# Macaron block: expert feed-forward, causal linear attention, expert feed-forward

A Trainium2 kernel in raw Bass, and a series of changes to it. Each change is traced through the code, then its result is given.

The kernel runs `ffn(0)`, a causal linear attention over `B` sequences, and `ffn(1)`. Its bank views fix `NI` at 32 and `NE` at 64, so `NS` is 32 and `QSL` is 8. In each `ffn`, `scan`, `table`, `slots`, `spread` and `match` on DVE and `differences`, `look_up` and `token_rows` on PE work out which token fills each expert slot. Then 32 chunks of two experts each run as a software pipeline: Pool gathers rows into `GAT`, PE runs `xb_turn`, `hidden`, `expert_out` and `merge`, ACT runs `copy_xbT` and `silu`, and DVE runs `gate`, `weigh` and `add_second`. The eight PSUM banks are reused between these stages, and only counted semaphores order the engines.

## The inputs

The reference program's inputs, by name, type and shape:

~~~text
L0_attn_x: float32 [8, 512, 128]
L0_attn_W_qkv: float32 [128, 384]
L0_attn_b_qkv: float32 [384]
L0_attn_W_out: float32 [128, 128]
L0_attn_b_out: float32 [128]
L0_ffn_gate_w: float32 [64, 128]
L0_ffn_gate_b: float32 [64]
L0_ffn_w1: float32 [64, 88, 128]
L0_ffn_w2: float32 [64, 128, 88]
L0_ffn_w3: float32 [64, 88, 128]
L0_ffn_ws1: float32 [176, 128]
L0_ffn_ws2: float32 [128, 176]
L0_ffn_ws3: float32 [176, 128]
~~~

## The kernel

This version passes the check below. Parts that the changes do not touch are left out, as marked.

~~~python
from contextlib import ExitStack
import concourse.bass as bass
from concourse import mybir
ALU = mybir.AluOpType
ACT = mybir.ActivationFunctionType
AX = mybir.AxisListType.X
F32 = mybir.dt.float32
BF16 = mybir.dt.bfloat16
I32 = mybir.dt.int32
P = 128
TOPK = 6
CAP = 64
LN_EPS = 1e-5
FEAT_EPS = 1e-4
DEN_EPS = 1e-6
HEADS = 16
CHUNK = 32
def macaron_kernel(nc, x, w_qkv, b_qkv, w_out, b_out, gate_wT, gate_b, w1T, w2T, w3T, ws1T, ws2T, ws3T, out):
    B, L, D = x.shape
    T = B * L
    NI = T // P
    NE = gate_wT.shape[1]
    I = w1T.shape[2]
    NS = NE * CAP // P
    E = D // HEADS
    VW = HEADS * (E + 1)
    HV = VW // 2
    GW = 4 * (E + 1)
    NQ = L // P
    NC = P // CHUNK
    RC = NI + 1
    RWD = D + NE
    RING = 15
    AHEAD = 11
    NQT = 4
    HE = NE // NQT
    QSL = NS // NQT
    NG = 4
    GI = NI // NG
    NSH = NI // 4
    EARLY = 2
    SPREAD, ROW_TURN, MATCH = (4, 10, 18), (5, 11, 19), (6, 11, 19)
    QS = float(E) ** -0.5
    STATES = (0, 1)
    AFTER = ((), (0, 1), (2,), (3,))
    ctx = ExitStack()
    with ctx:
        def sb(name, shape, dt=F32):
            return ctx.enter_context(nc.sbuf_tensor(name, shape, dt))
        def sem(name):
            return ctx.enter_context(nc.semaphore(name))
        rows_d = nc.dram_tensor("rows_d", (T, RWD), F32, kind="Internal").ap()
        planes_d = [nc.dram_tensor(f"planes{f}_d", (2 * T, D), F32, kind="Internal").ap() for f in range(2)]
        attn_d = nc.dram_tensor("attn_d", (T, D), F32, kind="Internal").ap()
        X = sb("X", [P, NI, D])
        A = sb("A", [P, NI, D])
        XT = sb("XT", [P, T])
# ... lines 58 to 63 left out
        ring = sb("ring", [P, 6 * P])
        ident = sb("ident", [P, P])
        before = sb("before", [P, P])
        causal = sb("causal", [P, CHUNK])
# ... lines 68 to 78 left out
        plane0 = sb("plane0", [P, NS])
        ones = sb("ones", [CAP, CAP])
        gate_s = sb("gate_s", [P, NE])
        gateb = sb("gateb", [P, NE])
# ... lines 83 to 91 left out
        top8 = sb("top8", [P, NI, 8])
        sl = sb("sl", [P, 2, NS])
        tok_i = sb("tok_i", [P, NS], I32)
        put_i = sb("put_i", [P, NS], I32)
        eps = sb("eps", [P, 1])
        zeros = sb("zeros", [P, 4 * D])
        PL = sb("PL", [P, NI * D])
        slot_ce = sb("slot_ce", [P, CAP, NE], BF16)
        bn = sb("bn", [P, NI, 6])
        mv = sb("mv", [P, NI, 2])
        A_flat = A[:, :, :].rearrange("p i d -> p (i d)")
        SC = Bb[:, 0:NI * NE].rearrange("p (i e) -> p i e", i=NI)
        G = Bb[:, NI * NE:2 * NI * NE].bitcast(BF16).rearrange("p (h c e) -> p h c e", h=NQT, c=CAP)
        GAT = A_flat[:, 0:RING * RWD].rearrange("p (s w) -> p s w", s=RING)
        DR = A_flat[:, RING * RWD:RING * RWD + NE * RC // 2].bitcast(BF16).rearrange("p (e r) -> p e r", e=NE)
        Y = Bb[:, 0:NS * D].rearrange("p (s d) -> p s d", s=NS)
        BI = Cb[:, 0:NI * (NE + 2)].rearrange("p (i e) -> p i e", i=NI)
        RP = Cb[:, NI * (NE + 2):2 * NI * (NE + 2)].rearrange("p (i e) -> p i e", i=NI)
        EX = Eb[:, :].rearrange("p (i e) -> p i e", i=NI)
        M = Bb[:, NI * NE + 2 * CAP * HE // 2:2 * NI * NE].bitcast(BF16).rearrange("p (e i) -> p e i", e=NE)
        CUM = Eb[:, NE * NI // 2:NE * NI].bitcast(BF16).rearrange("p (e i) -> p e i", e=NE)
        LE = top8[:, :, :].rearrange("p a b -> p (a b)").rearrange("p (s i) -> p s i", i=NI)
        ROWS = Eb[0:CAP, :].rearrange("p (s c) -> p s c", s=NS)
        SAME = Eb[CAP:P, :].rearrange("p (s c) -> p s c", s=NS)
        XBT = [ring[:, k * P:(k + 1) * P] for k in range(2)]
        o = 2 * P
        SG = [ring[0:I, o + k * P:o + (k + 1) * P] for k in range(2)]
        o += 2 * P
        GT = [ring[0:I, o + k * P:o + (k + 1) * P] for k in range(2)]
        SHE = [PL[0:I, 1024 * n:1024 * n + 512] for n in range(2 * EARLY)]
        H3E = [PL[0:I, 1024 * n + 512:1024 * n + 1024] for n in range(2 * EARLY)]
        SH = [Cb[0:I, 512 * k:512 * k + 512] for k in range(2)]
        HSL = [[Cb[0:I, 1024 + 512 * (2 * j + k):1536 + 512 * (2 * j + k)] for k in range(2)] for j in range(2)]
        def hs(g):
            n = g - NSH + EARLY
            return SHE[2 * n:2 * n + 2] if n >= 0 else HSL[g % 2]
        PR = A_flat[:, 0:4 * L]
        Q4 = A_flat[:, 4 * L:8 * L].rearrange("p (j t) -> p j t", j=4)
        VX = Bb[:, 0:NQ * NC * VW].rearrange("p (q h c f) -> p q h c f", q=NQ, h=HEADS, c=NC)
        o = NQ * NC * VW
        HTB, KT, QT = (Bb[:, o + k * L:o + (k + 1) * L] for k in range(3))
        SW = Cb[:, 0:NQ * NC * GW].rearrange("p (q c v) -> p q c v", q=NQ, c=NC)
        VN = Cb[:, o:o + NQ * VW].rearrange("p (q h f) -> p q h f", q=NQ, h=HEADS)
        EQ, RQ, AT, OO = (Eb[:, k * L:(k + 1) * L] for k in range(4))
        spare = w3s[:, :, :].rearrange("p e i -> p (e i)")
        QI, EK, RK = (spare[:, k * L:(k + 1) * L] for k in range(3))
        KN = spare[:, 4 * L + NQ * VW:4 * L + NQ * VW + NC * L].rearrange("p (c q k) -> p c q k", c=NC, q=NQ)
        AN = ring[:, 0:L].rearrange("p (c k) -> p c k", c=NC)
        bank = [ctx.enter_context(nc.psum_tensor(f"bank{k}", [P, 512], F32)) for k in range(4)]
        upper = ctx.enter_context(nc.psum_tensor("upper", [P, 4, 512], F32))
# ... lines 142 to 195 left out
        PRIMED = 1
# ... lines 197 to 230 left out
        HP = T // 2
        PLANES = (A_flat[:, 0:HP], A_flat[:, HP:T], PL[:, 0:HP], PL[:, HP:T])
        N_SMALL = 12
        SHARED = (1, 6)
        LOOK = (1, 6)
        EARLY_BANKS = ((6, 7), (0, 1))
        def shared_part(s):
            if NS <= s < NS + EARLY:
                return NSH - EARLY + s - NS, 2
            g, k = divmod(s - 8, 4)
            return (g, k) if 0 <= g < NSH - EARLY and k < 3 else None
        def early(g):
            return g >= NSH - EARLY
        def hidden_order(f, g, k):
            return f * 2 * NSH + (2 * (g - NSH + EARLY) if early(g) else 2 * (EARLY + g)) + k
        block = ctx.enter_context(nc.Block())
        def clear_planes(queue, f):
            for k in range(2):
                dst = planes_d[f][k * T:(k + 1) * T, :].rearrange("(p a i) d -> p a (i d)", p=P, i=4)
                queue.dma_start(dst, zeros[:, :].unsqueeze(1).broadcast_to([P, NI // 4, 4 * D])).then_inc(planes_zero, 16)
        @block.sync
        def _(sp):
            for g in range(NG):
                sp.dma_start(X[:, GI * g:GI * g + GI, :], x_blk[:, GI * g:GI * g + GI, :]).then_inc(part_in[g], 16)
            sp.dma_start(gate_s[:, :], gate_wT).then_inc(small_in, 16)
            sp.dma_start(gateb[:, :], gate_b.rearrange("(a e) -> a e", a=1).broadcast_to([P, NE])).then_inc(small_in, 16)
            sp.dma_start(ws1s[:, :], ws1T).then_inc(small_in, 16)
            sp.dma_start(ws3s[:, :], ws3T).then_inc(small_in, 16)
# ... lines 259 to 263 left out
            sp.dma_start(bq[:, 2:3], b_qkv[0:D].rearrange("(p a) -> p a", a=1)).then_inc(small_in, 16)
            sp.dma_start(bv[:, :], b_qkv[2 * D:3 * D].rearrange("(a e) -> a e", a=1).broadcast_to([P, D])).then_inc(small_in, 16)
            sp.dma_start(bo[:, :], b_out.rearrange("(a e) -> a e", a=1).broadcast_to([P, D])).then_inc(small_in, 16)
            def load_experts(h):
                ex = slice(HE * h, HE * h + HE)
                for dst, src in ((w1s, w1T), (w3s, w3T), (w2s, w2T)):
                    sp.dma_start(dst[:, ex, :], src[:, ex, :]).then_inc(w_in[h], 16)
# ... lines 271 to 316 left out
        def _(pool):
            made = [0]
            def then(ins):
                made[0] += 1
                ins.then_inc(const_step, 1)
                pool.wait_ge(const_step, made[0])
            def keep(t, op, base, pattern, per_partition, fill):
                then(pool.affine_select(out=t, in_=t, compare_op=op, fill=fill, base=base, pattern=pattern,
                                        channel_multiplier=per_partition))
            def count(t, base, pattern, per_partition):
                then(pool.iota(t, pattern=pattern, base=base, channel_multiplier=per_partition,
                               allow_small_or_imprecise_dtypes=True))
# ... lines 329 to 364 left out
            pool.iota(slot_ce[:, :, :], pattern=[[1, CAP], [0, NE]], base=0, channel_multiplier=0,
                      allow_small_or_imprecise_dtypes=True).then_inc(const_done, 1)
            for f in range(2):
                pool.wait_ge(small_in, 16 * N_SMALL)
# ... lines 369 to 392 left out
                for s in range(NS):
                    ahead = min(NS, s + AHEAD)
                    for t in range(fetched, ahead):
                        pool.wait_ge(tokens_ready, NQT * f + t // QSL + 1)
                        n = f * (NS // 8) + t // 8
                        if n:
# ... lines 399 to 407 left out
                    def block_diagonal(b):
                        pool.wait_ge(v_ready, b + 1)
                        pool.wait_ge(o_ps, PRIMED + b)
                        for c in range(NC):
                            pool.tensor_tensor(out=VX[:, :, :, c, :].rearrange("p q h f -> p (q h) f"),
                                               in0=VN.rearrange("p q h f -> p (q h) f"),
                                               in1=chm[:, c:c + 1].unsqueeze(2).broadcast_to([P, NQ * HEADS, E + 1]),
                                               op=ALU.mult).then_inc(vx_ready, 1)
# ... lines 416 to 418 left out
        def _(act):
            act.wait_ge(ident_ready, 1)
            def norm(n, token_order, exponentials=None):
                def copies(j):
                    for g in (2 * j, 2 * j + 1):
                        act.wait_ge(xT_ps, n * NSH + g + 1)
                        if token_order:
                            dst = XT[:, :].rearrange("d (p i) -> d i p", i=NI)[:, 4 * g:4 * g + 4, :]
                            src = bank[g % 2][:, :].rearrange("d (i p) -> d i p", i=4)
                        else:
                            dst, src = XT[:, 512 * g:512 * g + 512], bank[g % 2][:, :]
                        act.activation(dst, src, ACT.Copy).then_inc(xT_sb, 1)
                def normalise(j):
                    act.wait_ge(scale_ready, NG * n + j + 1)
                    for i in range(GI * j, GI * j + GI):
                        ins = act.activation(A[:, i, :], X[:, i, :], ACT.Identity, bias=st[:, 1, i:i + 1],
                                             scale=st[:, 4, i:i + 1])
                    ins.then_inc(normed[j], 1)
# ... lines 437 to 450 left out
            def ffn(f):
                def exponentials(g):
                    act.wait_ge(shifted, NG * f + g + 1)
                    for i in range(GI * g, GI * g + GI):
                        ins = act.activation(EX[:, i, :], bank[2 + g][:, (i % GI) * NE:(i % GI + 1) * NE], ACT.Exp,
                                             bias=st[:, 5, i:i + 1], accum_out=st[:, 6, i:i + 1])
                    ins.then_inc(exp_done, 1)
# ... lines 458 to 467 left out
                def copy_differences(h):
                    act.wait_ge(dr_ps, NQT * f + h + 1)
                    act.activation(DR[:, HE * h:HE * h + HE, 0:NI], bank[3 + h % 2][:, :].rearrange("p (e i) -> p e i", e=HE),
                                   ACT.Copy).then_inc(dr_sb, 1)
                for h in range(2):
                    copy_differences(h)
                def shared_silu(g, k):
                    n = hidden_order(f, g, k)
                    act.wait_ge(sh_ps, n + 1)
                    act.wait_ge(sh_gated, n - 1)
                    act.activation(SH[k], bank[SHARED[0]][0:I, :], ACT.Silu).then_inc(sh_silu, 1)
                def copy_xbT(s):
                    act.wait_ge(xbT_ps, f * NS + s + 1)
                    if s >= 2:
                        act.wait_ge(h_ps, f * NS + s - 1)
                    act.activation(XBT[s % 2], bank[(0, 5)[s % 2]][:, 0:P], ACT.Copy).then_inc(xbT_sb, 1)
                def silu(s):
                    act.wait_ge(h_ps, f * NS + s + 1)
                    if s >= 2:
                        act.wait_ge(gated, f * NS + s - 1)
                    act.activation(SG[s % 2], bank[2 + s % 2][0:I, 0:P], ACT.Silu).then_inc(silu_done, 1)
# ... lines 489 to 506 left out
            def slice_h(b):
                act.wait_ge(v_ps, PRIMED + b)
                act.activation(HTB, XT[:, bass.ds(b * L, L)], ACT.Copy).then_inc(hTb_sb, 1)
            def features(b):
                act.wait_ge(qT_ps, b + 1)
                act.wait_ge(q_ready, PRIMED + b)
                act.activation(EQ, bank[0][:, :], ACT.Exp, bias=bq[:, 2:3], scale=QS).then_inc(q_read, 1)
                act.activation(RQ, bank[0][:, :], ACT.Relu, bias=bq[:, 2:3], scale=QS).then_inc(q_read, 1)
                act.wait_ge(kT_ps, b + 1)
                act.wait_ge(k_ready, PRIMED + b)
                act.activation(EK, bank[1][:, :], ACT.Exp, bias=bq[:, 1:2]).then_inc(k_read, 1)
                act.activation(RK, bank[1][:, :], ACT.Relu, bias=bq[:, 1:2]).then_inc(k_read, 1)
            def split_q(b):
                act.wait_ge(q_ready, PRIMED + b + 1)
                act.wait_ge(sc_ps, PRIMED + 4 * b)
                for j in range(4):
                    act.activation(Q4[:, j, :], QT, ACT.Copy, scale=hm[:, j:j + 1]).then_inc(q4_ready, 1)
                act.wait_ge(o_ps, PRIMED + b)
                act.activation(QI, QT, ACT.Copy).then_inc(qi_ready, 1)
            def copy_kn(b):
                act.wait_ge(kn_ps, b + 1)
                act.wait_ge(kv_ps, PRIMED + NQ * b)
                for c in range(NC):
                    act.activation(KN[:, c, :, :].rearrange("p q k -> p (q k)"), bank[3][:, :], ACT.Copy,
                                   scale=upto[:, c:c + 1]).then_inc(kn_sb, 1)
            def copy_anT(b):
                act.wait_ge(anT_ps, PRIMED + b + 1)
                act.wait_ge(pr_ps, PRIMED + b)
                act.activation(AT, bank[3][:, :], ACT.Copy).then_inc(anT_sb, 1)
# ... lines 536 to 554 left out
            copy_kn(0)
            step(0, first=True)
            with act.Fori(0, B - 3) as i:
                step(i + 1)
            step(B - 2)
            step(B - 1, last=True)
            copy_anT(B - 1)
            ffn(1)
        @block.tensor
        def _(pe):
            pe.wait_ge(ident_ready, 1)
            def xT(n, g):
                pe.wait_ge(normed[g // 2], n + 1)
                if g >= 2:
                    pe.wait_ge(xT_sb, n * NSH + g - 1)
                for i in range(4 * g, 4 * g + 4):
                    ins = pe.transpose(bank[g % 2][:, (i % 4) * P:(i % 4 + 1) * P], A[:, i, :], ident[:, :])
                ins.then_inc(xT_ps, 1)
            def ffn(f):
                def logits(g):
                    pe.wait_ge(xT_sb, 2 * f * NSH + 2 * g + 2)
                    for i in range(8 * g, 8 * g + 8):
                        ins = pe.matmul(bank[2 + g][:, (i % 8) * NE:(i % 8 + 1) * NE], XT[:, i * P:(i + 1) * P],
                                        gate_s[:, :], start=True, stop=True)
                    ins.then_inc(logits_ps, 1)
                for g in range(NG):
# ... lines 581 to 588 left out
                def shared_hidden(g, k):
                    n = hidden_order(f, g, k)
                    if early(g):
                        if n % (2 * NSH) >= 2:
                            pe.wait_ge(sh_silu, n - 1)
                        banks = EARLY_BANKS[n % 2]
                    else:
                        pe.wait_ge(sh_gated, n)
                        if k == 0:
                            pe.wait_ge(z_added, f * NSH + g)
                            pe.wait_ge(same_ready, NQT * f + (2, 3, 3, 4, 4, 4)[g])
                        banks = SHARED
                    for w, bk in zip((ws1s, ws3s), banks):
                        ins = pe.matmul(bank[bk][0:I, :], w[:, k * I:(k + 1) * I], XT[:, 512 * g:512 * g + 512],
                                        start=True, stop=True)
                    ins.then_inc(sh_ps, 1)
                def shared_out(g):
                    n = f * NSH + g
                    if g == 0:
                        pe.wait_ge(tokens_ready, NQT * (f + 1))
                    pe.wait_ge(sh_gated, hidden_order(f, g, 1) + 1)
                    if n:
                        pe.wait_ge(z_added, n)
                    for i in range(4):
                        for k in range(2):
                            ins = pe.matmul(bank[SHARED[0]][:, i * D:(i + 1) * D], hs(g)[k][:, i * P:(i + 1) * P],
                                            ws2s[:, k, :], start=(k == 0), stop=(k == 1))
                    ins.then_inc(z_ps, 1)
                def differences(h):
                    ex = slice(HE * h, HE * h + HE)
                    pe.wait_ge(scanned, NQT * f + h + 1)
                    pe.matmul(bank[7][:, HE * h:HE * h + HE], before_b[:, :], CUM[:, ex, NI - 1], start=True, stop=True).then_inc(lo_ps, 1)
                    if h >= 2:
                        pe.wait_ge(dr_sb, NQT * f + h - 1)
                    bk = bank[3 + h % 2][:, :].rearrange("p (e i) -> p e i", e=HE)
                    pe.matmul(bk, step_b[:, :], CUM[:, ex, :], start=True, stop=False)
                    pe.matmul(bk, next_b[:, :], CUM[:, ex, NI - 1:NI].broadcast_to([P, HE, NI]), start=False, stop=True).then_inc(dr_ps, 1)
                def look_up(h):
                    pe.wait_ge(table_ready, NQT * f + h + 1)
                    pe.wait_ge(dr_sb, NQT * f + h + 1)
                    if h >= 2:
                        pe.wait_ge(tokens_ready, NQT * f + h - 1)
                    if h == 3:
                        pe.wait_ge(same_ready, NQT * f + 1)
                    for j in range(HE):
                        k, q = j % 2, j // 2
                        ins = pe.matmul(bank[LOOK[h % 2]][CAP * k:CAP * k + CAP, q * RC:(q + 1) * RC],
                                        G[:, h, :, j], DR[:, HE * h + j, :], start=True, stop=True)
                    ins.then_inc(look_ps, 1)
                for g in range(NSH - EARLY, NSH):
                    for k in range(2):
                        shared_hidden(g, k)
                pe.wait_ge(sh_silu, 2 * (f * NSH + EARLY))
                pe.wait_ge(cast_done, 1)
                for h in range(2):
                    differences(h)
                    look_up(h)
                if f:
                    pe.wait_ge(w3_in, 16)
                def xb_turn(s):
                    pe.wait_ge(gathered[s % 8], 16 * (f * (NS // 8) + s // 8 + 1))
                    if s >= 2:
                        pe.wait_ge(xbT_sb, f * NS + s - 1)
                    pe.transpose(bank[(0, 5)[s % 2]][:, 0:P], GAT[:, s % RING, 0:D], ident[:, :]).then_inc(xbT_ps, 1)
                def hidden(s):
                    if f == 0 and s % QSL == 0:
                        pe.wait_ge(w_in[s // QSL], 48)
                    pe.wait_ge(xbT_sb, f * NS + s + 1)
                    if s >= 2:
                        pe.wait_ge(gated, f * NS + s - 1)
                    for w, off in ((w1s, 0), (w3s, P)):
                        for k in range(2):
                            cols = slice(off + CAP * k, off + CAP * k + CAP)
                            ins = pe.matmul(bank[2 + s % 2][0:I, cols], w[:, 2 * s + k, :],
                                            XBT[s % 2][:, CAP * k:CAP * k + CAP], start=True, stop=True)
                    ins.then_inc(h_ps, 1)
                def token_rows(h):
                    pe.wait_ge(rows_set, NQT * f + h + 1)
                    if NQT * f + h:
                        pe.wait_ge(same_ready, NQT * f + h)
                    ss = slice(QSL * h, QSL * h + QSL)
                    pe.matmul(bank[LOOK[1]][CAP:P, :], ones[:, :], ROWS[:, ss, :].rearrange("p s c -> p (s c)"),
                              start=True, stop=True).then_inc(rows_ps, 1)
                def merge(s):
                    if s % QSL == 0:
                        pe.wait_ge(same_ready, NQT * f + s // QSL + 1)
                    pe.wait_ge(weighed, f * NS + s + 1)
                    pe.matmul(bank[(4, 7)[s % 2]][0:CAP, D:2 * D], SAME[:, s, :], Y[CAP:P, s, :], start=True, stop=True)\
                        .then_inc(merged, 1)
                def expert_out(s):
                    pe.wait_ge(gated, f * NS + s + 1)
                    if s >= 2:
                        pe.wait_ge(y_sb, f * NS + s - 1)
                    for k in range(2):
                        ins = pe.matmul(bank[(4, 7)[s % 2]][CAP * k:CAP * k + CAP, 0:D], GT[s % 2][:, CAP * k:CAP * k + CAP],
                                        w2s[:, 2 * s + k, :], start=True, stop=True)
                    ins.then_inc(y_ps, 1)
                for s in range(NS + 3):
                    if s < NS:
                        xb_turn(s)
                    if s >= 3:
                        merge(s - 3)
                    if 1 <= s <= NS:
                        hidden(s - 1)
                    if s == 2:
                        pe.wait_ge(dr_sb, NQT * (f + 1))
                    if 2 <= s < NS + 2:
                        expert_out(s - 2)
                    if s in ROW_TURN:
                        token_rows(1 + ROW_TURN.index(s))
                    if s == 0:
                        differences(2)
                        look_up(2)
                        token_rows(0)
                    elif s == 1:
                        differences(3)
                    elif s == 2:
                        look_up(3)
                    part = shared_part(s)
                    if part and part[1] < 2:
                        shared_hidden(*part)
                    elif part:
                        shared_out(part[0])
            ffn(0)
            for g in range(NSH):
                xT(1, g)
            pe.wait_ge(xT_sb, 2 * NSH)
            for s in (v_ps, sc_ps, kv_ps, o_ps):
                pe.sem_inc(s, PRIMED)
            def project(b):
                pe.wait_ge(hTb_sb, b + 1)
                if not (isinstance(b, int) and b == 0):
                    pe.wait_ge(kv_sb, PRIMED + NQ * (b - 1))
                    pe.wait_ge(q_read, 2 * b)
                    pe.wait_ge(v_ready, b)
                    pe.wait_ge(k_read, 2 * b)
                pe.matmul(bank[0][:, :], wqkv[:, 0:D], HTB, start=True, stop=True).then_inc(qT_ps, 1)
                pe.matmul(bank[1][:, :], wqkv[:, D:2 * D], HTB, start=True, stop=True).then_inc(kT_ps, 1)
                for q in range(NQ):
                    ins = pe.matmul(bank[2][:, q * D:(q + 1) * D], HTB[:, q * P:(q + 1) * P], wqkv[:, 2 * D:3 * D],
                                    start=True, stop=True)
                ins.then_inc(v_ps, 1)
            def turn_k(b):
                if not (isinstance(b, int) and b == 0):
                    pe.wait_ge(oo_ready, PRIMED + b - 1)
                pe.wait_ge(k_ready, PRIMED + b + 1)
                for q in range(NQ):
                    ins = pe.transpose(bank[3][:, q * P:(q + 1) * P], KT[:, q * P:(q + 1) * P], ident[:, :])
                ins.then_inc(kn_ps, 1)
            def turn_out(b):
                if not (isinstance(b, int) and b == B - 1):
                    pe.wait_ge(kn_sb, PRIMED + NC * (b + 2))
                pe.wait_ge(an_ready, PRIMED + b + 1)
                for c in range(NC):
                    ins = pe.transpose(bank[3][:, c * P:(c + 1) * P], AN[:, c, :], ident[:, :])
                ins.then_inc(anT_ps, 1)
            def project_out(b):
                pe.wait_ge(anT_sb, PRIMED + b + 1)
                for c in range(NC):
                    ins = pe.matmul(bank[3][:, c * D:(c + 1) * D], AT[:, c * P:(c + 1) * P], wout[:, :],
                                    start=True, stop=True)
                ins.then_inc(pr_ps, 1)
            def step(b):
# ... lines 752 to 755 left out
                for g in range(4):
                    rows = slice(32 * g, 32 * g + 32)
                    for q in range(NQ):
                        for c in range(NC):
                            t0 = q * P + c * CHUNK
                            ins = pe.matmul(bank[4 + g][CHUNK * c:CHUNK * c + CHUNK, q * P:(q + 1) * P]
                                            .rearrange("p (j t) -> p j t", j=4),
                                            KT[rows, t0:t0 + CHUNK], Q4[rows, :, t0:t0 + CHUNK],
                                            start=True, stop=True)
                    ins.then_inc(sc_ps, 1)
                    if g == 1:
# ... lines 767 to 770 left out
                    for q in AFTER[g]:
                        if q >= len(STATES):
                            pe.wait_ge(kv_sb, PRIMED + NQ * b + q + 1 - len(STATES))
                        for c in range(NC if q < NQ - 1 else NC - 1):
                            for j in range(4):
                                ins = pe.matmul(bank[STATES[q % len(STATES)]][32 * j:32 * j + 32, c * GW:(c + 1) * GW],
                                                KN[:, c, q, 32 * j:32 * j + 32],
                                                VN[:, q, 4 * j:4 * j + 4, :].rearrange("p h f -> p (h f)"),
                                                start=True, stop=True)
                        ins.then_inc(kv_ps, 1)
                project_out(b - 1)
                pe.wait_ge(vx_ready, PRIMED + NC * (b + 1))
                for h in range(HEADS):
# ... lines 784 to 790 left out
                    for q in range(NQ):
                        o = (h // 4) * L + q * P + (h % 4) * CHUNK
                        pe.matmul(ob[32 * q:32 * q + 32, :, h % 4, :], PR[:, o:o + CHUNK],
                                  VX[:, q, h, :, :], start=(h % 4 == 0), stop=False, skip_group_check=True)
                for g in range(4):
                    rows = slice(32 * g, 32 * g + 32)
                    for c in range(NC):
                        for q in range(NQ):
# ... lines 799 to 815 left out
        def _(dve):
            steps = [0]
            def then(ins):
                steps[0] += 1
                ins.then_inc(dve_step, 1)
                dve.wait_ge(dve_step, steps[0])
            def over(v, n):
                return v.unsqueeze(2).broadcast_to([P, v.shape[1], n])
            dve.memset(zeros[:, :], 0.0).then_inc(zero_set, 1)
            dve.memset(top8[:, :, :], 0.0)
            def norm(n):
# ... lines 827 to 843 left out
                def stats(g):
                    for i in range(GI * g, GI * g + GI):
                        ins = dve.bn_stats(bn[:, i, :], X[:, i, :])
                    then(ins)
                    for i in range(GI * g, GI * g + GI):
                        ins = dve.bn_aggr(mv[:, i, :], bn[:, i, :])
                    ins.then_inc(stats_ready, 1)
                def scales(g):
                    dve.wait_ge(std_ready, NG * n + g + 1)
                    cols = slice(GI * g, GI * g + GI)
                    then(dve.reciprocal(st[:, 4, cols], st[:, 3, cols]))
                    dve.scalar_tensor_tensor(st[:, 1, cols], mv[:, cols, 0], -1.0, st[:, 4, cols], ALU.mult, ALU.mult)\
                        .then_inc(scale_ready, 1)
# ... lines 857 to 869 left out
            def ffn(f):
# ... lines 871 to 880 left out
                def shift(g):
                    dve.wait_ge(logits_ps, NG * f + g + 1)
                    lg = bank[2 + g][:, :].rearrange("p (i e) -> p i e", i=GI)
                    tiles = slice(GI * g, GI * g + GI)
                    then(dve.tensor_reduce(st[:, 6, tiles], lg, AX, ALU.max))
                    dve.tensor_scalar(st[:, 5, tiles], st[:, 6, tiles], -1.0, None, ALU.mult).then_inc(shifted, 1)
                def total(g):
                    dve.wait_ge(exp_done, NG * f + g + 1)
                    tiles = slice(GI * g, GI * g + GI)
                    dve.reciprocal(st[:, 7, tiles], st[:, 6, tiles]).then_inc(recip_ready, 1)
                def top(g):
                    dve.wait_ge(biased, NG * f + g + 1)
                    tiles = slice(GI * g, GI * g + GI)
                    for i in range(GI * g, GI * g + GI):
                        ins = dve.max(top8[:, i, :], BI[:, i, 0:NE])
# ... lines 896 to 917 left out
                def scan(h):
                    ex = slice(HE * h, HE * h + HE)
                    dve.tensor_tensor_scan(CUM[:, ex, :].rearrange("p e i -> p (e i)"), seg[:, :],
                                           M[:, ex, :].rearrange("p e i -> p (e i)"), 0.0, ALU.mult, ALU.add)\
                        .then_inc(scanned, 1)
                def table(h):
                    ex = slice(HE * h, HE * h + HE)
                    dve.wait_ge(lo_ps, NQT * f + h + 1)
                    then(dve.tensor_scalar(lo_b[:, ex], bank[7][:, ex], float(CAP), None, ALU.min))
                    dve.tensor_tensor(G[:, h, :, :], slot_ce[:, :, ex], lo_b[:, ex].unsqueeze(1).broadcast_to([P, CAP, HE]),
                                      ALU.is_ge).then_inc(table_ready, 1)
                def slots(h):
                    ss = slice(QSL * h, QSL * h + QSL)
                    dve.wait_ge(look_ps, NQT * f + h + 1)
                    bk = bank[LOOK[h % 2]][:, 0:QSL * RC].rearrange("p (s r) -> p s r", s=QSL)
                    then(dve.tensor_scalar(LE[:, 0:QSL, :], bk[:, :, 0:NI], c_of_p[:, 0:1], None, ALU.is_le))
                    then(dve.tensor_reduce(sl[:, 0, ss], LE[:, 0:QSL, :], AX, ALU.add))
                    then(dve.tensor_tensor(sl[:, 1, ss], sl[:, 0, ss], bk[:, :, NI], ALU.add))
                    dve.tensor_copy(tok_i[:, ss], sl[:, 1, ss])
                    dve.scalar_tensor_tensor(put_i[0:CAP, ss], sl[0:CAP, 1, ss], 2.0, plane0[0:CAP, ss], ALU.mult, ALU.add)\
                        .then_inc(tokens_ready, 1)
                def spread(h):
                    ss = slice(QSL * h, QSL * h + QSL)
                    dve.tensor_tensor(ROWS[:, ss, :], ident[0:CAP, 0:CAP].unsqueeze(1).broadcast_to([CAP, QSL, CAP]),
                                      sl[0:CAP, 1, ss].unsqueeze(2).broadcast_to([CAP, QSL, CAP]), ALU.mult).then_inc(rows_set, 1)
                def match(h):
                    ss = slice(QSL * h, QSL * h + QSL)
                    dve.wait_ge(rows_ps, NQT * f + h + 1)
                    then(dve.tensor_tensor(SAME[:, ss, :], bank[LOOK[1]][CAP:P, :].rearrange("p (s c) -> p s c", s=QSL),
                                           sl[CAP:P, 1, ss].unsqueeze(2).broadcast_to([CAP, QSL, CAP]), ALU.is_equal))
                    then(dve.tensor_reduce(sl[CAP:P, 0, ss], SAME[:, ss, :], AX, ALU.max))
                    then(dve.scalar_tensor_tensor(sl[CAP:P, 0, ss], sl[CAP:P, 0, ss], float(T), sl[CAP:P, 1, ss], ALU.mult, ALU.add))
                    dve.scalar_tensor_tensor(put_i[CAP:P, ss], sl[CAP:P, 0, ss], 2.0, plane0[CAP:P, ss], ALU.mult, ALU.add)\
                        .then_inc(same_ready, 1)
                scan(0)
                scan(1)
                table(0)
                slots(0)
                scan(2)
                table(1)
                scan(3)
                slots(1)
                spread(0)
                table(2)
                def gate(s):
                    dve.wait_ge(silu_done, f * NS + s + 1)
                    if s >= 2:
                        dve.wait_ge(y_ps, f * NS + s - 1)
                    dve.tensor_tensor(GT[s % 2], SG[s % 2], bank[2 + s % 2][0:I, P:2 * P], ALU.mult).then_inc(gated, 1)
                def shared_gate(g, k):
                    n = hidden_order(f, g, k)
                    dve.wait_ge(sh_silu, n + 1)
                    if early(g):
                        h = n % (2 * NSH)
                        dve.tensor_tensor(SHE[h], SHE[h], H3E[h], ALU.mult).then_inc(sh_gated, 1)
                        return
                    if f or g >= 2:
                        dve.wait_ge(z_ps, f * NSH + g - 1)
                    dve.tensor_tensor(HSL[g % 2][k], SH[k], bank[SHARED[1]][0:I, :], ALU.mult).then_inc(sh_gated, 1)
                def shared_add(g):
                    xg = X[:, 4 * g:4 * g + 4, :].rearrange("p i d -> p (i d)")
                    dve.wait_ge(z_ps, f * NSH + g + 1)
                    dve.scalar_tensor_tensor(xg, bank[SHARED[0]][:, :], 0.5, xg, ALU.mult, ALU.add).then_inc(z_added, 1)
                def weigh(s):
                    dve.wait_ge(y_ps, f * NS + s + 1)
                    for k in range(2):
                        rows = slice(CAP * k, CAP * k + CAP)
                        col = D + 2 * s + k
                        ins = dve.tensor_scalar(Y[rows, s, :], bank[(4, 7)[s % 2]][rows, 0:D], GAT[rows, s % RING, col:col + 1], None,
                                                ALU.mult)
                    ins.then_inc(weighed, 1)
                def add_second(s):
                    dve.wait_ge(merged, f * NS + s + 1)
                    dve.tensor_tensor(Y[0:CAP, s, :], bank[(4, 7)[s % 2]][0:CAP, D:2 * D], Y[0:CAP, s, :], ALU.add).then_inc(y_sb, 1)
                for s in range(NS + 3):
                    if 1 <= s <= NS:
                        gate(s - 1)
                    if s == 1:
                        match(0)
                    if s >= 3:
                        add_second(s - 3)
                    if 2 <= s < NS + 2:
                        weigh(s - 2)
                    if s == 1:
                        slots(2)
                    elif s == 2:
                        table(3)
                    elif s == 3:
                        slots(3)
                    elif s in SPREAD:
                        spread(1 + SPREAD.index(s))
                    elif s in MATCH:
                        match(1 + MATCH.index(s))
                    if s in (3, 4):
                        for k in range(2):
                            shared_gate(NSH - EARLY + s - 3, k)
                    part = shared_part(s)
                    if part and part[1] < 2:
                        shared_gate(*part)
                    elif part:
                        shared_add(part[0])
            ffn(0)
            norm(1)
            then(dve.memset(VN, 1.0))
            for s in (q_ready, k_ready, kv_sb, oo_ready, an_ready):
                dve.sem_inc(s, PRIMED)
            def feature(b, k, e, r, dst, last_readers):
                dve.wait_ge((q_read, k_read)[k], 2 * (b + 1))
                dve.tensor_scalar(e, e, 1.0, FEAT_EPS, ALU.min, ALU.add).then_inc(phi_step, 1)
                dve.wait_ge(phi_step, 2 * b + k + 1)
                if not (isinstance(b, int) and b == 0 and k == 0):
                    dve.wait_ge(*last_readers)
                dve.tensor_tensor(dst, e, r, ALU.add).then_inc((q_ready, k_ready)[k], 1)
            def value(b):
                dve.wait_ge(v_ps, PRIMED + b + 1)
                if not (isinstance(b, int) and b == 0):
                    dve.wait_ge(vx_ready, PRIMED + NC * b)
                    dve.wait_ge(kv_ps, PRIMED + NQ * b)
                dve.tensor_tensor(VN[:, :, :, 0:E],
                                  bank[2][:, :].rearrange("p (q h f) -> p q h f", q=NQ, h=HEADS),
                                  bv[:, :].rearrange("p (h f) -> p h f", h=HEADS).unsqueeze(1)
                                  .broadcast_to([P, NQ, HEADS, E]), ALU.add).then_inc(v_ready, 1)
            def q_feature(b):
                n = 0 if isinstance(b, int) and b == 0 else b
                feature(b, 0, EQ, RQ, QT, (qi_ready, n))
            def k_feature(b):
                feature(b, 1, EK, RK, KT, (sc_ps, PRIMED + 4 * b))
            def project_bias(b):
                dve.wait_ge(pr_ps, PRIMED + b + 1)
                dve.wait_ge(oo_stored, PRIMED + b)
                dve.tensor_tensor(OO.rearrange("p (c d) -> p c d", c=NC),
                                  bank[3][:, :].rearrange("p (c d) -> p c d", c=NC),
                                  bo[:, :].unsqueeze(1).broadcast_to([P, NC, D]), ALU.add).then_inc(oo_ready, 1)
            def step(b, first=False, last=False):
                if not last:
                    q_feature(b + 1)
                for g in range(4):
# ... lines 1055 to 1057 left out
                    dve.tensor_tensor(PR[:, g * L:(g + 1) * L].rearrange("p (n t) -> p n t", t=CHUNK),
                                      bank[4 + g][:, :].rearrange("p (n t) -> p n t", t=CHUNK),
                                      causal[:, :].unsqueeze(1).broadcast_to([P, L // CHUNK, CHUNK]),
                                      ALU.mult).then_inc(sc_sb, 1)
                    for q in AFTER[g]:
                        n = NC if q < NQ - 1 else NC - 1
                        dve.wait_ge(kv_ps, PRIMED + NQ * b + q + 1)
                        dve.tensor_tensor(SW[:, q, 0:n, :].rearrange("p c (j f) -> p c j f", j=4),
                                          bank[STATES[q % len(STATES)]][:, 0:n * GW].rearrange("p (c j f) -> p c j f", c=n, j=4),
                                          hm[:, :].unsqueeze(1).unsqueeze(3).broadcast_to([P, n, 4, E + 1]),
                                          ALU.mult).then_inc(kv_sb, 1)
                        if q:
# ... lines 1070 to 1072 left out
                            dve.tensor_tensor(SW[:, q, 0:n, :], SW[:, q, 0:n, :],
                                              SW[:, q - 1, NC - 1:NC, :].broadcast_to([P, n, GW]), ALU.add).then_inc(sb_ready, 1)
                if last:
                    dve.sem_inc(k_ready, 1)
# ... lines 1077 to 1091 left out
                dve.tensor_tensor(AN[:, :, :].rearrange("p c (g h f) -> p g c h f", g=4, h=4),
                                  upper[:, :, 0:NC * GW].rearrange("p g (c h f) -> p g c h f", c=NC, h=4)[:, :, :, :, 0:E],
                                  rec.rearrange("p (g c h) -> p g c h", g=4, c=NC).unsqueeze(4)
                                  .broadcast_to([P, 4, NC, 4, E]), ALU.mult).then_inc(an_ready, 1)
            value(0)
            q_feature(0)
# ... lines 1098 to 1105 left out
def kernel(**inputs):
# ... lines 1107 to 1129 left out
    for name, v in laid.items():
        v = _np.ascontiguousarray(v)
        arrays[f"in_{name}"] = v
        args.append(nc.dram_tensor(f"in_{name}", v.shape, _mybir.dt.from_np(v.dtype), kind="ExternalInput").ap())
    out = nc.dram_tensor("out_x", laid["x"].shape, _mybir.dt.from_np(laid["x"].dtype), kind="ExternalOutput").ap()
# ... lines 1135 to 1138 left out
~~~

## The check

Each version is built for the chip and then run in the instruction-level simulator with its race detector on. The run must end, and the outputs must be finite and agree with the reference within bounds. A version can fail by a data race (a PSUM bank conflict among them), a semaphore race, a deadlock, NaN or inf, wrong values, a read of memory that it has not written, or a refusal by the build. The simulator fills memory that was never written with NaN and refuses most reads of bytes that still belong to an earlier tile.

## Change 1, to the kernel above

~~~diff
--- before.py
+++ after.py
@@ -628,8 +628,6 @@
                     pe.wait_ge(dr_sb, NQT * f + h + 1)
                     if h >= 2:
                         pe.wait_ge(tokens_ready, NQT * f + h - 1)
-                    if h == 3:
-                        pe.wait_ge(same_ready, NQT * f + 1)
                     for j in range(HE):
                         k, q = j % 2, j // 2
                         ins = pe.matmul(bank[LOOK[h % 2]][CAP * k:CAP * k + CAP, q * RC:(q + 1) * RC],
~~~

The change removes from `look_up` the PE wait on `same_ready` that came before the matmuls of `h == 3`. Two things are to be checked: whether `match(0)` has read the rows of `token_rows(0)` in bank 6 before `look_up(3)` writes that bank, and whether `slots(1)` has finished reading bank 6 by then.

`match(0)` runs in DVE turn `s == 1`. Its first instruction reads `bank[LOOK[1]][CAP:P, :]`, which is bank 6, and is wrapped in `then`, so `dve.wait_ge(dve_step, steps[0])` stops DVE until that read has completed. `table(3)` stands in turn `s == 2` and raises `table_ready` to 4f + 4. `look_up(3)` keeps `pe.wait_ge(table_ready, NQT * f + h + 1)`, also 4f + 4, so its matmuls into columns 0 to 263 of bank 6 follow the read.

`slots(1)` reads bank 6 twice, through `bk[:, :, 0:NI]` and `bk[:, :, NI]`, both under `then`. Only its last instruction raises `tokens_ready` to 4f + 2. `look_up(3)` keeps `pe.wait_ge(tokens_ready, NQT * f + h - 1)`, which is the same 4f + 2, so these reads are over as well.

Later users of `match(0)` carry their own waits: `merge(0)` asks for `same_ready` of 4f + 1, and so does `token_rows(1)`. Bank 6 has no reader left when `look_up(3)` writes it.

Verdict: it passes the check.

Result: the version passed the check.

## Change 2, to the kernel above

~~~diff
--- before.py
+++ after.py
@@ -31,7 +31,7 @@
     RC = NI + 1
     RWD = D + NE
     RING = 15
-    AHEAD = 11
+    AHEAD = 10
     NQT = 4
     HE = NE // NQT
     QSL = NS // NQT
@@ -683,17 +683,17 @@
                         ins = pe.matmul(bank[(4, 7)[s % 2]][CAP * k:CAP * k + CAP, 0:D], GT[s % 2][:, CAP * k:CAP * k + CAP],
                                         w2s[:, 2 * s + k, :], start=True, stop=True)
                     ins.then_inc(y_ps, 1)
-                for s in range(NS + 3):
+                for s in range(NS + 2):
                     if s < NS:
                         xb_turn(s)
-                    if s >= 3:
-                        merge(s - 3)
+                    if s == 2:
+                        pe.wait_ge(dr_sb, NQT * (f + 1))
+                    if s >= 2:
+                        expert_out(s - 2)
                     if 1 <= s <= NS:
                         hidden(s - 1)
-                    if s == 2:
-                        pe.wait_ge(dr_sb, NQT * (f + 1))
-                    if 2 <= s < NS + 2:
-                        expert_out(s - 2)
+                    if s >= 2:
+                        merge(s - 2)
                     if s in ROW_TURN:
                         token_rows(1 + ROW_TURN.index(s))
                     if s == 0:
@@ -702,7 +702,7 @@
                         token_rows(0)
                     elif s == 1:
                         differences(3)
-                    elif s == 2:
+                    elif s == 3:
                         look_up(3)
                     part = shared_part(s)
                     if part and part[1] < 2:
@@ -989,15 +989,15 @@
                 def add_second(s):
                     dve.wait_ge(merged, f * NS + s + 1)
                     dve.tensor_tensor(Y[0:CAP, s, :], bank[(4, 7)[s % 2]][0:CAP, D:2 * D], Y[0:CAP, s, :], ALU.add).then_inc(y_sb, 1)
-                for s in range(NS + 3):
+                for s in range(NS + 2):
+                    if s >= 2:
+                        weigh(s - 2)
                     if 1 <= s <= NS:
                         gate(s - 1)
                     if s == 1:
                         match(0)
-                    if s >= 3:
-                        add_second(s - 3)
-                    if 2 <= s < NS + 2:
-                        weigh(s - 2)
+                    if s >= 2:
+                        add_second(s - 2)
                     if s == 1:
                         slots(2)
                     elif s == 2:
~~~

The change reorders the expert loops of PE and DVE so that `merge` and `add_second` run one turn earlier, moves `look_up(3)` to `s == 3`, and sets `AHEAD` to 10. Two things are to be checked: whether `table(3)` has read its columns of `bank[7]` before `expert_out(1)` writes them, and whether the waits among `expert_out`, `weigh`, `merge` and `add_second` form no cycle.

`table(3)` stands in DVE turn `s == 2`, now behind `weigh(0)`, `gate(1)` and `add_second(0)`, and reads columns 48 to 63 of `bank[7]`. On PE, `expert_out(1)` follows `xb_turn(3)` in turn `s == 3` and writes columns 0 to 127 of `bank[7]`. It waits for `gated` of f * NS + 2, which `gate(1)` raises before `table(3)`, and chunk 1 skips the wait on `y_sb`. `look_up(3)`, which does wait for `table_ready`, now closes turn 3. Once `merge(0)` releases `add_second(0)`, DVE goes on to `table(3)` while PE goes on to `expert_out(1)`, and no wait orders the two.

PE turn `s` issues `expert_out(s - 2)`, `hidden(s - 1)`, `merge(s - 2)`, and DVE turn `s` issues `weigh(s - 2)`, `gate(s - 1)`, `add_second(s - 2)`. Each waits only on work issued earlier, so no cycle forms.

The Trainium skill, page "PSUM — Partial Sum Buffer", calls a TensorE write beside a VectorE read of one bank and quadrant an error. Here the counts themselves can be overwritten too.

Verdict: it fails with a data race.

Result: the version failed with a data race.

~~~text
PsumBankConflict: PSUM bank conflict (core 0): DVE READ(upper) and the earlier PE WRITE(upper) both use PSUM bank 7, partitions 0-31, and nothing orders them: the earlier instruction is PE instruction #149 and engine DVE is only synchronized with PE instructions through #147. Two engines may not access one 2048-byte PSUM bank within the same 32-partition quadrant at the same time, reads included and whether or not their bytes overlap (here partitions 0-63 on PE and 0-127 on DVE): the bank is one single-ported RAM per partition and the hardware does not arbitrate. On trn2 the NEFF runs to completion and NRT reports TRAINIUM_NC_ERROR_TYPE_PSUM_COLLISION (NRT_EXEC_COMPLETED_WITH_ERR, code 1004), a colliding read can return corrupted data and a colliding Activation or DVE write is mostly dropped; measured for every pairing of a PE write, an Activation read or write and a DVE read or write in one block, clean across quadrants and across banks. Order the two with a semaphore wait, or put them on different banks. (neuron-cc's scheduler fences such pairs, in a pass concourse does not run; Tile serializes the accesses to each PSUM bank.)
[cut]
~~~

## Change 3, to the kernel above

This one passes the check and is taken as given; some later changes start from it.

~~~diff
--- before.py
+++ after.py
@@ -683,17 +683,19 @@
                         ins = pe.matmul(bank[(4, 7)[s % 2]][CAP * k:CAP * k + CAP, 0:D], GT[s % 2][:, CAP * k:CAP * k + CAP],
                                         w2s[:, 2 * s + k, :], start=True, stop=True)
                     ins.then_inc(y_ps, 1)
-                for s in range(NS + 3):
+                for s in range(NS + 2):
                     if s < NS:
                         xb_turn(s)
-                    if s >= 3:
-                        merge(s - 3)
+                    if s == 2:
+                        pe.wait_ge(dr_sb, NQT * (f + 1))
+                    if s == 3:
+                        pe.wait_ge(table_ready, NQT * (f + 1))
+                    if s >= 2:
+                        expert_out(s - 2)
                     if 1 <= s <= NS:
                         hidden(s - 1)
-                    if s == 2:
-                        pe.wait_ge(dr_sb, NQT * (f + 1))
-                    if 2 <= s < NS + 2:
-                        expert_out(s - 2)
+                    if s >= 2:
+                        merge(s - 2)
                     if s in ROW_TURN:
                         token_rows(1 + ROW_TURN.index(s))
                     if s == 0:
~~~

## Change 4, on top of change 3

This one passes the check and is taken as given; some later changes start from it.

~~~diff
--- before.py
+++ after.py
@@ -31,7 +31,7 @@
     RC = NI + 1
     RWD = D + NE
     RING = 15
-    AHEAD = 11
+    AHEAD = 10
     NQT = 4
     HE = NE // NQT
     QSL = NS // NQT
@@ -640,9 +640,15 @@
                         shared_hidden(g, k)
                 pe.wait_ge(sh_silu, 2 * (f * NSH + EARLY))
                 pe.wait_ge(cast_done, 1)
+                def keep_busy(n):
+                    for _ in range(n):
+                        pe.matmul(bank[2][:, :], ident[:, :], XT[:, 0:512], start=True, stop=True)
+                keep_busy(4)
                 for h in range(2):
                     differences(h)
+                    keep_busy(2)
                     look_up(h)
+                    keep_busy(2)
                 if f:
                     pe.wait_ge(w3_in, 16)
                 def xb_turn(s):
@@ -688,8 +694,6 @@
                         xb_turn(s)
                     if s == 2:
                         pe.wait_ge(dr_sb, NQT * (f + 1))
-                    if s == 3:
-                        pe.wait_ge(table_ready, NQT * (f + 1))
                     if s >= 2:
                         expert_out(s - 2)
                     if 1 <= s <= NS:
@@ -699,6 +703,7 @@
                     if s in ROW_TURN:
                         token_rows(1 + ROW_TURN.index(s))
                     if s == 0:
+                        keep_busy(2)
                         differences(2)
                         look_up(2)
                         token_rows(0)
@@ -991,15 +996,15 @@
                 def add_second(s):
                     dve.wait_ge(merged, f * NS + s + 1)
                     dve.tensor_tensor(Y[0:CAP, s, :], bank[(4, 7)[s % 2]][0:CAP, D:2 * D], Y[0:CAP, s, :], ALU.add).then_inc(y_sb, 1)
-                for s in range(NS + 3):
+                for s in range(NS + 2):
+                    if s >= 2:
+                        weigh(s - 2)
                     if 1 <= s <= NS:
                         gate(s - 1)
                     if s == 1:
                         match(0)
-                    if s >= 3:
-                        add_second(s - 3)
-                    if 2 <= s < NS + 2:
-                        weigh(s - 2)
+                    if s >= 2:
+                        add_second(s - 2)
                     if s == 1:
                         slots(2)
                     elif s == 2:
~~~

## Change 5, on top of change 4

~~~diff
--- before.py
+++ after.py
@@ -31,7 +31,7 @@
     RC = NI + 1
     RWD = D + NE
     RING = 15
-    AHEAD = 10
+    AHEAD = 11
     NQT = 4
     HE = NE // NQT
     QSL = NS // NQT
@@ -694,6 +694,8 @@
                         xb_turn(s)
                     if s == 2:
                         pe.wait_ge(dr_sb, NQT * (f + 1))
+                    if s == 3:
+                        pe.wait_ge(table_ready, NQT * (f + 1))
                     if s >= 2:
                         expert_out(s - 2)
                     if 1 <= s <= NS:
@@ -1003,8 +1005,10 @@
                         gate(s - 1)
                     if s == 1:
                         match(0)
-                    if s >= 2:
-                        add_second(s - 2)
+                    if s >= 3:
+                        add_second(s - 3)
+                    if 2 <= s < NS + 2:
+                        weigh(s - 2)
                     if s == 1:
                         slots(2)
                     elif s == 2:
~~~

The change sets `AHEAD` to 11, restores the `table_ready` wait at `s == 3`, and in the DVE loop replaces `add_second(s - 2)` by `add_second(s - 3)` and a further `weigh(s - 2)`. Two things are to be checked: whether `add_second` raises `y_sb` once for each of the `NS` chunks, and whether each count of `weighed` that `merge` awaits stands for its own chunk.

The DVE loop keeps `range(NS + 2)`, so `s` ends at 33 and `add_second(s - 3)` covers chunks 0 to 30. `y_sb` rises by 31 in `ffn(0)`, while `add(31)` on Pool awaits 32 there. That hang comes only with the last chunk of `ffn(0)`.

Turn `s` now calls `weigh(s - 2)` twice, so `weighed` rises by two per chunk and `merge(1)` can pass on the counts of chunk 0. The repeat itself breaks earlier, in turn 2 of `ffn(0)`. The first `weigh(0)` writes `Y[rows, s, :]`, which lies in `Bb`; `gate(1)` follows; the second `weigh(0)` writes the same elements. It waits only for `y_ps` of 1, already reached, and no `then` stands between.

The Trainium skill, page "VectorE: DVE Perf Modes", says the drain after a Vector instruction is no fence for its data. Both writes hold the same product, so this pair alone would not harm a chip's bytes, but the check sees two unordered writes.

Verdict: it fails with a data race.

Result: the version failed with a data race.

~~~text
RaceCondition: Single-core race (core 0)
WRITE(Bb) without proper synchronization with prior op WRITE(Bb) which is DVE instruction #208, but this WRITE is only synchronized with DVE instructions through #205.
Prior Instruction I-4210 : DVE TensorScalarPtr wait:S[y_ps]>=1 out=[dt.float32@Bb_set:[[4160, 64], [1, 128]]] in=[dt.float32@upper_set:[[2048, 64], [1, 128]], dt.float32@A_set+128:[[4096, 64], [1, 1]]] op0=AluOpType.mult reverse0=False op1=AluOpType.bypass reverse1=False apply_transpose=False is_tensor_scalar_addr=False is_scalar_tensor_tensor=False is_tensor_tensor_scan=False negate_second_output=False 
[cut]
~~~

## Change 6, on top of change 4

~~~diff
--- before.py
+++ after.py
@@ -640,15 +640,9 @@
                         shared_hidden(g, k)
                 pe.wait_ge(sh_silu, 2 * (f * NSH + EARLY))
                 pe.wait_ge(cast_done, 1)
-                def keep_busy(n):
-                    for _ in range(n):
-                        pe.matmul(bank[2][:, :], ident[:, :], XT[:, 0:512], start=True, stop=True)
-                keep_busy(4)
                 for h in range(2):
                     differences(h)
-                    keep_busy(2)
                     look_up(h)
-                    keep_busy(2)
                 if f:
                     pe.wait_ge(w3_in, 16)
                 def xb_turn(s):
@@ -694,6 +688,8 @@
                         xb_turn(s)
                     if s == 2:
                         pe.wait_ge(dr_sb, NQT * (f + 1))
+                    if s == 3:
+                        pe.wait_ge(table_ready, NQT * (f + 1))
                     if s >= 2:
                         expert_out(s - 2)
                     if 1 <= s <= NS:
@@ -703,13 +699,12 @@
                     if s in ROW_TURN:
                         token_rows(1 + ROW_TURN.index(s))
                     if s == 0:
-                        keep_busy(2)
                         differences(2)
                         look_up(2)
                         token_rows(0)
                     elif s == 1:
                         differences(3)
-                    elif s == 2:
+                    elif s == 3:
                         look_up(3)
                     part = shared_part(s)
                     if part and part[1] < 2:
@@ -1007,7 +1002,6 @@
                         add_second(s - 2)
                     if s == 1:
                         slots(2)
-                    elif s == 2:
                         table(3)
                     elif s == 3:
                         slots(3)
~~~

The change removes `keep_busy`, adds a `table_ready` wait at `s == 3`, moves `look_up(3)` to `s == 3`, and moves `table(3)` to DVE turn `s == 1`. Two things are to be checked: whether `differences(3)` can raise `lo_ps` without needing DVE work placed after `table(3)`, and whether `table(3)` has read `bank[7]` before `expert_out(1)` writes it.

`differences(3)` stands in PE turn 1 behind `xb_turn(1)` and `hidden(0)`. Its first matmul raises `lo_ps` and waits only for `scanned` of 4f + 4, and `scan(3)` runs before the DVE loop. PE turn 0 needs `table(2)`, `slots(0)` and `spread(0)`, also ahead of that loop, and `hidden(0)` has no wait on DVE. Before `table(3)`, DVE turn 1 runs `gate(0)`, `match(0)` and `slots(2)`, which need `hidden(0)`, `token_rows(0)` and `look_up(2)`. PE issues all three before `differences(3)`, so `lo_ps` arrives.

`table(3)` reads columns 48 to 63 of `bank[7]` under `then`, and its next instruction raises `table_ready` to 4f + 4. In PE turn 3, `pe.wait_ge(table_ready, NQT * (f + 1))` asks for that count ahead of `expert_out(1)`. The wait of `expert_out(1)` on `gated` also needs `gate(1)`, which stands in DVE turn 2 behind `table(3)`. `slots(3)` follows `weigh(1)`, `gate(2)` and `add_second(1)`, whose PE partners precede `look_up(3)` in turn 3, so the later `look_up(3)` closes no circle.

Verdict: it passes the check.

Result: the version passed the check.

## Change 7, on top of change 4

~~~diff
--- before.py
+++ after.py
@@ -709,7 +709,7 @@
                         token_rows(0)
                     elif s == 1:
                         differences(3)
-                    elif s == 2:
+                    elif s == 3:
                         look_up(3)
                     part = shared_part(s)
                     if part and part[1] < 2:
~~~

The change moves `look_up(3)` on PE from turn `s == 2` to the end of turn `s == 3`. Two things are to be checked: whether `slots(3)` gets its `look_ps` count and is done with bank 6 before `token_rows(1)` writes it, and whether some wait still holds `expert_out(1)` until `table(3)` has read `bank[7]`.

`look_up(3)` now closes PE turn 3 behind `expert_out(1)`, `hidden(2)` and `merge(1)`. `slots(3)` waits for `look_ps` of 4f + 4 in DVE turn 3 behind `weigh(1)`, `gate(2)` and `add_second(1)`, which need those three. Its reads of bank 6 are under `then`, and `spread(1)` in DVE turn 4 raises the `rows_set` count that `token_rows(1)` awaits in PE turn 5. Bank 6 is in order.

`table(3)` reads columns 48 to 63 of `bank[7]` in DVE turn 2, behind `weigh(0)`, `gate(1)` and `add_second(0)`. In the version it starts from, the wait of `look_up(3)` on `table_ready` came in PE turn 2, ahead of `expert_out(1)` in turn 3, and turn 3 has no such wait of its own. What remains is `same_ready` and `weighed` in `merge(0)`, and `gated` of f * NS + 2, raised by `gate(1)` before `table(3)`. Chunk 1 skips `y_sb`.

`merge(0)` releases `add_second(0)`. DVE then reads `bank[7]` in `table(3)` while PE, after `xb_turn(3)`, writes columns 0 to 127 of it, with nothing ordering them.

Verdict: it fails with a data race.

Result: the version failed with a data race.

~~~text
PsumBankConflict: PSUM bank conflict (core 0): DVE READ(upper) and the earlier PE WRITE(upper) both use PSUM bank 7, partitions 0-31, and nothing orders them: the earlier instruction is PE instruction #163 and engine DVE is only synchronized with PE instructions through #161. Two engines may not access one 2048-byte PSUM bank within the same 32-partition quadrant at the same time, reads included and whether or not their bytes overlap (here partitions 0-63 on PE and 0-127 on DVE): the bank is one single-ported RAM per partition and the hardware does not arbitrate. On trn2 the NEFF runs to completion and NRT reports TRAINIUM_NC_ERROR_TYPE_PSUM_COLLISION (NRT_EXEC_COMPLETED_WITH_ERR, code 1004), a colliding read can return corrupted data and a colliding Activation or DVE write is mostly dropped; measured for every pairing of a PE write, an Activation read or write and a DVE read or write in one block, clean across quadrants and across banks. Order the two with a semaphore wait, or put them on different banks. (neuron-cc's scheduler fences such pairs, in a pass concourse does not run; Tile serializes the accesses to each PSUM bank.)
[cut]
~~~

## Change 8, on top of change 3

~~~diff
--- before.py
+++ after.py
@@ -31,7 +31,7 @@
     RC = NI + 1
     RWD = D + NE
     RING = 15
-    AHEAD = 11
+    AHEAD = 10
     NQT = 4
     HE = NE // NQT
     QSL = NS // NQT
@@ -704,7 +704,7 @@
                         token_rows(0)
                     elif s == 1:
                         differences(3)
-                    elif s == 2:
+                    elif s == 3:
                         look_up(3)
                     part = shared_part(s)
                     if part and part[1] < 2:
@@ -991,7 +991,9 @@
                 def add_second(s):
                     dve.wait_ge(merged, f * NS + s + 1)
                     dve.tensor_tensor(Y[0:CAP, s, :], bank[(4, 7)[s % 2]][0:CAP, D:2 * D], Y[0:CAP, s, :], ALU.add).then_inc(y_sb, 1)
-                for s in range(NS + 3):
+                for s in range(NS + 2):
+                    if s >= 2:
+                        weigh(s - 2)
                     if 1 <= s <= NS:
                         gate(s - 1)
                     if s == 1:
~~~

The change sets `AHEAD` to 10, moves `look_up(3)` to `s == 3`, shortens the DVE expert loop to `NS + 2` turns, and adds a `weigh(s - 2)` at the head of each turn. Two things are to be checked: whether `weighed` rises once per chunk as `merge` counts it, and whether `add_second` runs for every chunk that waiters on `y_sb` expect.

`weigh` raises `weighed` once per call, and turn `s` now calls `weigh(s - 2)` at its head and again behind `gate(s - 1)`. In turn 2 of `ffn(0)` the first `weigh(0)` writes `Y[0:CAP, 0, :]`, part of `Bb`. The second writes the same elements after `gate(1)`, and its only wait, `y_ps` of 1, was met before the first. No `then` or other wait on DVE's own completion lies between, so two writes of `Y` stand unordered. They carry the same product, so the pair alone would leave a chip's bytes right.

The doubled count harms more. The first copy frees `merge(0)`, which may write columns 128 to 255 of bank 4 while the second copy reads that bank, and `merge(1)` can pass on chunk 0's second count. The write pair lies wholly in DVE's stream, unordered however far PE has come.

With 34 turns, `add_second(s - 3)` ends at chunk 30, so `y_sb` gains 31. In `ffn(0)`, `add(31)` on Pool awaits 32 with 31 raised. That hang comes only with the last chunk, behind the write pair of turn 2.

Verdict: it fails with a data race.

Result: the version failed with a data race.

~~~text
RaceCondition: Single-core race (core 0)
WRITE(Bb) without proper synchronization with prior op WRITE(Bb) which is DVE instruction #208, but this WRITE is only synchronized with DVE instructions through #205.
Prior Instruction I-4182 : DVE TensorScalarPtr wait:S[y_ps]>=1 out=[dt.float32@Bb_set:[[4160, 64], [1, 128]]] in=[dt.float32@upper_set:[[2048, 64], [1, 128]], dt.float32@A_set+128:[[4096, 64], [1, 1]]] op0=AluOpType.mult reverse0=False op1=AluOpType.bypass reverse1=False apply_transpose=False is_tensor_scalar_addr=False is_scalar_tensor_tensor=False is_tensor_tensor_scan=False negate_second_output=False 
[cut]
~~~

## Change 9, to the kernel above

~~~diff
--- before.py
+++ after.py
@@ -943,8 +943,12 @@
                 def match(h):
                     ss = slice(QSL * h, QSL * h + QSL)
                     dve.wait_ge(rows_ps, NQT * f + h + 1)
-                    then(dve.tensor_tensor(SAME[:, ss, :], bank[LOOK[1]][CAP:P, :].rearrange("p (s c) -> p s c", s=QSL),
-                                           sl[CAP:P, 1, ss].unsqueeze(2).broadcast_to([CAP, QSL, CAP]), ALU.is_equal))
+                    for j in range(2):
+                        sj = slice(QSL * h + QSL // 2 * j, QSL * h + QSL // 2 * (j + 1))
+                        ins = dve.tensor_tensor(SAME[:, sj, :],
+                                                bank[(0, 5)[j]][CAP:P, 2 * P:4 * P].rearrange("p (s c) -> p s c", s=QSL // 2),
+                                                sl[CAP:P, 1, sj].unsqueeze(2).broadcast_to([CAP, QSL // 2, CAP]), ALU.is_equal)
+                    then(ins)
                     then(dve.tensor_reduce(sl[CAP:P, 0, ss], SAME[:, ss, :], AX, ALU.max))
                     then(dve.scalar_tensor_tensor(sl[CAP:P, 0, ss], sl[CAP:P, 0, ss], float(T), sl[CAP:P, 1, ss], ALU.mult, ALU.add))
                     dve.scalar_tensor_tensor(put_i[CAP:P, ss], sl[CAP:P, 0, ss], 2.0, plane0[CAP:P, ss], ALU.mult, ALU.add)\
~~~

The change makes `match` build `SAME` in two halves, read from columns `2 * P:4 * P` of banks 0 and 5 instead of from `bank[LOOK[1]]`. Two things are to be checked: whether those columns hold the rows that `token_rows` wrote for this `h`, and whether the single `then(ins)` completes both halves of `SAME` before the `tensor_reduce` reads them.

`token_rows` still writes `bank[LOOK[1]][CAP:P, :]`, bank 6, and raises `rows_ps`. `match(0)` waits for that count and then reads columns 256 to 511 of bank 0 on partitions 64 to 127, which `token_rows` never writes. Bank 0 is in use by `xb_turn`: chunk 2 transposes into `bank[(0, 5)[s % 2]][:, 0:P]` on all partitions in PE turn 2.

`match(0)` follows `gate(0)` in DVE turn 1, so it comes after `hidden(0)`. From there PE runs `differences(3)`, which waits for `scanned` and `dr_sb`, and `xb_turn(2)`, which waits for `gathered[2]` and `xbT_sb`. None of these counts comes from `match(0)`. The transpose and the read of bank 0 are unordered. The Trainium skill, page "PSUM — Partial Sum Buffer", says disjoint columns of one bank and quadrant still collide.

`then(ins)` counts the second half only; both halves go down one FIFO queue, so the `tensor_reduce` place is sound. `SAME` would also compare tokens with foreign numbers, but the conflict arises at the read, before any result is used.

Verdict: it fails with a data race.

Result: the version failed with a data race.

~~~text
PsumBankConflict: PSUM bank conflict (core 0): DVE READ(bank0) and the earlier PE WRITE(bank0) both use PSUM bank 0, partitions 64-95, and nothing orders them: the earlier instruction is PE instruction #140 and engine DVE is only synchronized with PE instructions through #136. Two engines may not access one 2048-byte PSUM bank within the same 32-partition quadrant at the same time, reads included and whether or not their bytes overlap (here partitions 0-127 on PE and 64-127 on DVE): the bank is one single-ported RAM per partition and the hardware does not arbitrate. On trn2 the NEFF runs to completion and NRT reports TRAINIUM_NC_ERROR_TYPE_PSUM_COLLISION (NRT_EXEC_COMPLETED_WITH_ERR, code 1004), a colliding read can return corrupted data and a colliding Activation or DVE write is mostly dropped; measured for every pairing of a PE write, an Activation read or write and a DVE read or write in one block, clean across quadrants and across banks. Order the two with a semaphore wait, or put them on different banks. (neuron-cc's scheduler fences such pairs, in a pass concourse does not run; Tile serializes the accesses to each PSUM bank.)
[cut]
~~~

## Change 10, to the kernel above

~~~diff
--- before.py
+++ after.py
@@ -989,7 +989,9 @@
                 def add_second(s):
                     dve.wait_ge(merged, f * NS + s + 1)
                     dve.tensor_tensor(Y[0:CAP, s, :], bank[(4, 7)[s % 2]][0:CAP, D:2 * D], Y[0:CAP, s, :], ALU.add).then_inc(y_sb, 1)
-                for s in range(NS + 3):
+                for s in range(NS + 2):
+                    if s >= 2:
+                        weigh(s - 2)
                     if 1 <= s <= NS:
                         gate(s - 1)
                     if s == 1:
~~~

The change shortens the DVE expert loop to `NS + 2` turns and adds a `weigh(s - 2)` at the head of each turn, before `gate(s - 1)`. Two things are to be checked: whether `add_second` still runs for all `NS` chunks so that `y_sb` reaches its awaited count, and whether `weighed` rises by one per chunk as `merge` assumes.

The DVE loop now ends at `s` of 33 while the call stays `add_second(s - 3)`, so chunks 0 to 30 are added and `y_sb` gains 31 per `ffn`. In `ffn(0)`, `add(31)` on Pool awaits 32. This hang lies at the last chunk of `ffn(0)`.

Each chunk is now weighed twice. In turn 2 of `ffn(0)`, DVE issues `weigh(0)`, `gate(1)` and `weigh(0)` again. Both copies write `Y[0:CAP, 0, :]` in `Bb`. The second waits only for `y_ps` of 1, which the first had already seen; `gate(1)` waits for `silu_done`, which says nothing of the first copy's write. No `then` separates them, so the two writes are unordered. Their values are equal, and the pair alone would not harm a chip's bytes.

`weighed` stands at 2 after that turn, so `merge(1)` in PE turn 4 need not wait for `weigh(1)`. That fault needs the second copy's count, so the unordered write comes first.

Verdict: it fails with a data race.

Result: the version failed with a data race.

~~~text
RaceCondition: Single-core race (core 0)
WRITE(Bb) without proper synchronization with prior op WRITE(Bb) which is DVE instruction #208, but this WRITE is only synchronized with DVE instructions through #205.
Prior Instruction I-4180 : DVE TensorScalarPtr wait:S[y_ps]>=1 out=[dt.float32@Bb_set:[[4160, 64], [1, 128]]] in=[dt.float32@upper_set:[[2048, 64], [1, 128]], dt.float32@A_set+128:[[4096, 64], [1, 1]]] op0=AluOpType.mult reverse0=False op1=AluOpType.bypass reverse1=False apply_transpose=False is_tensor_scalar_addr=False is_scalar_tensor_tensor=False is_tensor_tensor_scan=False negate_second_output=False 
[cut]
~~~
